# Multi-scale patch embedding, attention and top-2 expert feed-forward on sixteen sequences

A Trainium2 kernel in raw Bass, and a series of changes to it. Each change is traced through the code, then its result is given.

The kernel embeds patches of three sizes into 221 tokens per sequence, then runs layer norm, eight-head attention and a residual for each of 16 sequences, with routed expert feed-forward work for the first 1024 tokens. Each engine runs its own instruction stream, and the ScalarE and VectorE loops over `c` from -2 to 16 keep several sequences and expert rounds in flight. TensorE writes the PSUM tensors `s_ps`, `m_ps` and `e_ps`; ScalarE and VectorE drain them into SBUF, GpSimd does small arithmetic, scatters and weight fetches, and the sync queue loads and stores. The three banks of `m_ps` are reused by many steps, so named semaphores with running counts order every producer, consumer and reuse. The last token tile has only `N1` = 93 rows, and the 221 tokens are padded to 224 columns for the 32×32 block transposes.

## The inputs

The reference program's inputs, by name, type and shape:

~~~text
x: float32 [16, 512, 128]
L0_tok_W0: float32 [128, 1024]
L0_tok_b0: float32 [128]
L0_tok_pos0: float32 [1, 127, 128]
L0_tok_W1: float32 [128, 2048]
L0_tok_b1: float32 [128]
L0_tok_pos1: float32 [1, 63, 128]
L0_tok_W2: float32 [128, 4096]
L0_tok_b2: float32 [128]
L0_tok_pos2: float32 [1, 31, 128]
L0_tok_scale_emb: float32 [3, 128]
L0_attn_w_qkv: float32 [384, 128]
L0_attn_w_agg: float32 [128, 128]
L0_attn_b_agg: float32 [128]
L0_ffn_expert_weights: float32 [1024, 2]
L0_ffn_expert_indices: int32 [1024, 2]
L0_ffn_w1: float32 [8, 128, 512]
L0_ffn_w2: float32 [8, 512, 128]
~~~

## The kernel

This version passes the check below. Parts that the changes do not touch are left out, as marked.

~~~python
from contextlib import ExitStack
import concourse.bass as bass
from concourse import mybir
F32 = mybir.dt.float32
F32R = mybir.dt.float32r
I32 = mybir.dt.int32
U32 = mybir.dt.uint32
ALU = mybir.AluOpType
ACT = mybir.ActivationFunctionType
AX_X = mybir.AxisListType.X
P = 128
BATCH, CTX = 16, 512
PATCHES = (8, 16, 32)
N_SCALE = tuple((CTX - p) // (p // 2) + 1 for p in PATCHES)
N_AT = (0, N_SCALE[0], N_SCALE[0] + N_SCALE[1])
N = sum(N_SCALE)
N0, N1 = P, N - P
TILE_N = (N0, N1)
NE = N + 1
NB = -(-N // 32)
TAPS = sum(PATCHES)
TAP_AT = (0, PATCHES[0], PATCHES[0] + PATCHES[1])
GROUP = 8
GROUPS = BATCH // GROUP
HEADS, DH = 8, 16
HALF = HEADS // 2
EPS = 1e-5
PHASES = 4
T_FFN, TOP_K, EXPERTS, FFN = 1024, 2, 8, 512
FC = FFN // P
N_TILES = T_FFN * TOP_K // P + EXPERTS - 1
FFN_B = -(-T_FFN // N)
FJ = 2 * FFN_B
COLS = FJ * TOP_K
def ffn_rows(b, t):
    return max(0, min(TILE_N[t], T_FFN - N * b - P * t))
FFN_TILES = [(b, t) for b in range(FFN_B) for t in range(2) if ffn_rows(b, t)]
def table(b, t):
    return FFN_B * t + b
ROW = 132
ID = P
E0 = 7
ROUND_TILES = (3, 3, 3, 3, 3, 3, 3, 2)
ROUNDS = len(ROUND_TILES)
ROUND = max(ROUND_TILES)
TILES_BEFORE = [sum(ROUND_TILES[:n]) for n in range(ROUNDS + 1)]
assert TILES_BEFORE[-1] == N_TILES
WT_PARTS = ((0, 4), (4, 8), (8, 16), (16, 24), (24, 32), (32, 40), (40, 48), (48, 56))
X_SUBS = (1, 1)
X_PARTS = tuple((g, 0, 128 * m, 128 * m + 128) for g in range(GROUPS) for m in range(4))
UNITS = tuple(u for g in range(GROUPS) for u in (
    (0, g, ((0, 63, 0, 8),)), (0, g, ((63, 64, 0, 8),)), (1, g, ((0, 63, 0, 8),)), (2, g, ((0, 31, 0, 8),))))
FIRST = 4
UNIT_AT = {0: 0, 1: 127, 2: 190}
PLAN = {-2: (0, 14, 0, 0, 0), -1: (2, 5, 0, 0, 3), 0: (0, 12, 2, 5, 5), 1: (0, 12, 2, 5, 5), 2: (4, 8, 2, 5, 5),
        3: (0, 14, 4, 7, 7), 4: (6, 8, 4, 7, 7), 5: (6, 8, 4, 7, 7)}
KEEP = {}
C_IDENT, C_TRI, C_ONES, C_IOTA = 0, P, 2 * P, 3 * P
C_THR = C_IOTA + COLS * EXPERTS
C_LT = C_THR + P
C_TILE = C_LT + 64
C_SGN = C_TILE + N_TILES * EXPERTS
C_LOW = C_SGN + 1
C_IDS = C_LOW + 1
C_SEL = C_IDS + COLS
C_END = C_SEL + 2 * P
def piece_cols(piece):
    return piece[1] * piece[3]
def steps_of(u):
    scale, g, pieces = UNITS[u]
    return [(u, k, i, c) for i in range(len(pieces)) for k in range(3) for c in range(PATCHES[scale])]
LEFT = [s for u in range(FIRST, len(UNITS)) for s in steps_of(u)]
# ... lines 73 to 84 left out
UNIT_ENDS = unit_ends()
def units_for(b):
    return 1 + max(u for u, (scale, g, pieces) in enumerate(UNITS)
                   if any(GROUP * g + p[2] <= b < GROUP * g + p[2] + p[3] for p in pieces))
def w_parts_for(scale):
    return 1 + max(n for n, (lo, hi) in enumerate(WT_PARTS) if lo < TAP_AT[scale] + PATCHES[scale])
def x_parts_for(scale, g, piece):
    first, n, b0, nb = piece
    end = (first + n - 1) * (PATCHES[scale] // 2) + PATCHES[scale]
    size = GROUP // X_SUBS[g]
    subs = range(b0 // size, (b0 + nb - 1) // size + 1)
    return 1 + max(m for m, (gg, sub, lo, hi) in enumerate(X_PARTS) if gg == g and sub in subs and lo < end)
def build(nc, x0, x1, wt, pos, bias, wqkv, wagg, bagg, consts, ew, ei, w1, w2, z0, out):
    with ExitStack() as ctx:
        def sb(name, shape, dt=F32):
            return ctx.enter_context(nc.sbuf_tensor(name, shape, dt))
        def sem(name):
            return ctx.enter_context(nc.semaphore(name))
# ... lines 103 to 107 left out
        bagg_sb = sb("bagg_sb", [P, P])
        c_sb = sb("c_sb", [P, C_END])
        sel_r = sb("sel_r", [P, 2, P], F32R)
        ident_r = sb("ident_r", [P, P], F32R)
        hT = sb("hT", [P, GROUPS, GROUP, N])
        h_sb = sb("h_sb", [P, 2, P])
        hb = sb("hb", [P, 4, 2, P])
        stats = sb("stats", [P, 2, 6])
        mv = sb("mv", [P, 2, 2])
        var_eps = sb("var_eps", [P, 2])
        rstd = sb("rstd", [P, 2])
        eps_t = sb("eps_t", [P, 2])
        mhalf_t = sb("mhalf_t", [P, 2])
        z_sb = sb("z_sb", [P, 2, P])
        zT = sb("zT", [P, N])
        q_a = sb("q_a", [P, 2, 2, NE], F32R)
        k_hi = sb("k_hi", [P, 2, 2, NE], F32R)
        k_lo = sb("k_lo", [P, 2, 2, NE], F32R)
        v_aug = sb("v_aug", [P, 2, 2, HEADS, 32])
        nmax = sb("nmax", [P, 2, HALF, 32], F32R)
        nmaxT = sb("nmaxT", [P, NE], F32R)
        probs = sb("probs", [P, 2, HALF, 2, NE])
        warm = {ACT.Exp: sb("warm_exp", [P, 1]), ACT.Gelu: sb("warm_gelu", [P, 1])}
        o_tok = sb("o_tok", [P, 2, NB, 32])
        rden = sb("rden", [P, 2, NB])
        o_sb = sb("o_sb", [P, NB, 2, DH])
        o_T = sb("o_T", [P, NB * 32])
        h1 = sb("h1", [P, 2, 2, P])
        h1k = sb("h1k", [P, FFN_B, 2, P])
        ew_sb = sb("ew_sb", [P, FJ, TOP_K])
        idx_u = sb("idx_u", [P, N_TILES], U32)
        counts = sb("counts", [P, 2, COLS, EXPERTS])
        ei_sb = sb("ei_sb", [P, FJ, TOP_K], I32)
        ei_f = sb("ei_f", [P, COLS])
        onehot = sb("onehot", [P, COLS, EXPERTS])
        ahead = [sb(f"ahead{i}", [P, 16 + COLS, EXPERTS]) for i in range(2)]
        rank = sb("rank", [P, COLS, EXPERTS])
        cmp_t = sb("cmp_t", [P, EXPERTS, 16])
        tiles_e = sb("tiles_e", [P, EXPERTS])
        lt_t = sb("lt_t", [P, EXPERTS, EXPERTS])
# ... lines 148 to 161 left out
        def x_shape(g):
            return [P, X_SUBS[g], PHASES, CTX // PHASES, GROUP // X_SUBS[g]]
        with nc.sbuf_tensor("x_raw0", x_shape(0), F32) as x_raw0, \
                nc.sbuf_tensor("x_hi0", x_shape(0), F32R) as x_hi0, \
                nc.sbuf_tensor("x_raw1", x_shape(1), F32) as x_raw1, \
                nc.sbuf_tensor("x_hi1", x_shape(1), F32R) as x_hi1, \
                nc.sbuf_tensor("w_raw", [P, TAPS, P], F32) as w_raw, \
                nc.sbuf_tensor("w_hi", [P, TAPS, P], F32R) as w_hi:
            pass
        with nc.sbuf_tensor("x_lo0", x_shape(0), F32R) as x_lo0, \
                nc.sbuf_tensor("x_gap0", x_shape(0), F32), \
                nc.sbuf_tensor("x_lo1", x_shape(1), F32R) as x_lo1, \
                nc.sbuf_tensor("x_gap1", x_shape(1), F32), \
                nc.sbuf_tensor("w_lo", [P, TAPS, P], F32R) as w_lo:
# ... lines 176 to 185 left out
        s_ps = ctx.enter_context(nc.psum_tensor("s_ps", [P, 4, 512], F32))
        m_ps = ctx.enter_context(nc.psum_tensor("m_ps", [P, 3, 512], F32))
        e_ps = ctx.enter_context(nc.psum_tensor("e_ps", [P, 512], F32))
        z_dram = nc.dram_tensor("z_slots", (N_TILES * P, ROW), F32, kind="Internal").ap()
        y_dram = nc.dram_tensor("y_rows", (T_FFN * TOP_K + N_TILES * P, P), F32, kind="Internal").ap()
        ident = c_sb[:, C_IDENT:C_IDENT + P]
        consts_in, small_in = sem("consts_in"), sem("small_in")
        wqkv_in, agg_in = sem("wqkv_in"), sem("agg_in")
# ... lines 194 to 197 left out
        zero_set, z_cleared = sem("zero_set"), sem("z_cleared")
        pads_set, psum_set = sem("pads_set"), sem("psum_set")
        consts_r = sem("consts_r")
        comb_ready = sem("comb_ready")
        w_hi_ready, w_lo_ready = sem("w_hi_ready"), sem("w_lo_ready")
        x_hi_ready, x_lo_ready = sem("x_hi_ready"), sem("x_lo_ready")
        tok_done, hT_ready = sem("tok_done"), sem("hT_ready")
        h_turned, h_ready = sem("h_turned"), sem("h_ready")
        stats_ready, mv_ready = sem("stats_ready"), sem("mv_ready")
        eps_added, rstd_ready, hb_ready = sem("eps_added"), sem("rstd_ready"), sem("hb_ready")
        z_ready, z_turned, zT_ready = sem("z_ready"), sem("z_turned"), sem("zT_ready")
        q_done, k_done, v_done = sem("q_done"), sem("k_done"), sem("v_done")
        q_hi_ready, q_ready = sem("q_hi_ready"), sem("q_ready")
        k_hi_ready, k_ready, v_ready = sem("k_hi_ready"), sem("k_ready"), sem("v_ready")
        s1_done, max_ready = sem("s1_done"), sem("max_ready")
        max_placed, nmaxT_ready = sem("max_placed"), sem("nmaxT_ready")
        s2_done, probs_ready = sem("s2_done"), sem("probs_ready")
        pv_done, o_tok_ready = sem("pv_done"), sem("o_tok_ready")
        rden_ready, o_ready, oT_ready = sem("rden_ready"), sem("o_ready"), sem("oT_ready")
        agg_done, h1_ready = sem("agg_done"), sem("h1_ready")
        stored = [sem(f"stored{i}") for i in range(2)]
        route = sem("route")
        onehot_ready, counted, counts_ready, routed = (
            sem("onehot_ready"), sem("counted"), sem("counts_ready"), sem("routed"))
        stats2_ready, mv2_ready = sem("stats2_ready"), sem("mv2_ready")
        eps2_added, rstd2_ready, z2_ready = sem("eps2_added"), sem("rstd2_ready"), sem("z2_ready")
        z2_twice, idx_ready = sem("z2_twice"), sem("idx_ready")
        y_in = [sem(f"y_in{t}") for t in range(2)]
        scattered = [sem(f"scattered{i}") for i in range(2)]
        zs_in, zs_turned, zsT_ready = sem("zs_in"), sem("zs_turned"), sem("zsT_ready")
        w1_ready, hid_done, hidT_ready = sem("w1_ready"), sem("hid_done"), sem("hidT_ready")
        y_done, y_ready, y_out = sem("y_done"), sem("y_ready"), sem("y_out")
        combined, final_out = sem("combined"), sem("final_out")
        block = ctx.enter_context(nc.Block())
        @block.sync
        def _(sp):
            def load_wt(n):
                lo, hi = WT_PARTS[n]
                sp.dma_start(w_raw[:, lo:hi], wt[:, lo:hi]).then_inc(wt_in[n], 16)
            def load_x(m):
                g, sub, lo, hi = X_PARTS[m]
                ms = slice(lo // PHASES, hi // PHASES)
                sp.dma_start(x_raw[g][:, sub, :, ms], x_of[g][:, sub, :, ms]).then_inc(x_in[m], 16)
# ... lines 241 to 252 left out
            sp.dma_start(ei_sb[:], ei).then_inc(idx_in, 16)
            sp.dma_start(c_sb[:], consts).then_inc(consts_in, 16)
            load_wt(6)
            load_wt(7)
# ... lines 257 to 268 left out
            def store_h1(b):
                sp.wait_ge(h1_ready, b + 1)
                sp.dma_start(out[b][0:N0, :], h1[:, b % 2, 0, :]).then_inc(stored[b % 2], 16)
                sp.dma_start(out[b][N0:N, :], h1[0:N1, b % 2, 1, :]).then_inc(stored[b % 2], 16)
            def load_zs(n):
                if n:
                    sp.wait_ge(zs_turned, n)
                    sp.wait_ge(idx_ready, n)
                sp.dma_start(zs[:, 0:ROUND_TILES[n], :],
                             z_dram[TILES_BEFORE[n] * P:TILES_BEFORE[n + 1] * P, :].rearrange("(i p) d -> p i d", p=P)
                             ).then_inc(zs_in, 16)
# ... lines 280 to 305 left out
                        sp.dma_start(out[0:FFN_B].rearrange("b n d -> n b d")[P * t:P * t + TILE_N[t]],
                                     h1k[0:TILE_N[t], :, t, :]).then_inc(final_out, 16)
                if c > FFN_B:
                    store_h1(c - 1)
            sp.wait_ge(final_out, 32)
            for i in range(2):
                sp.wait_ge(stored[i], 32 * len([b for b in range(FFN_B, BATCH) if b % 2 == i]))
        @block.gpsimd
        def _(pool):
            g = nc.gpsimd
            g.memset(zero[:], 0.0).then_inc(zero_set, 1)
            g.memset(eps_t[:], EPS)
            g.memset(mhalf_t[:], -0.5)
            for part in (q_a, k_hi, k_lo):
                g.memset(part[:, :, :, N:NE].bitcast(F32), 0.0)
            g.memset(nmax[:].bitcast(F32), 0.0)
            g.memset(z2[:], 0.0)
            g.memset(v_aug[:], 0.0).then_inc(pads_set, 1)
            pool.wait_ge(pads_set, 1)
            g.memset(v_aug[:, :, :, :, DH:DH + 1], 1.0).then_inc(pads_set, 1)
            def stage1(b):
                if b == 0:
                    pool.wait_ge(agg_in, 32)
                pool.wait_ge(mv_ready, b * 2 + 2)
                g.tensor_tensor(var_eps[:], mv[:, :, 1], eps_t[:], ALU.add).then_inc(eps_added, 1)
                pool.wait_ge(eps_added, b + 1)
                g.tensor_tensor(rstd[:], var_eps[:], mhalf_t[:], ALU.pow).then_inc(rstd_ready, 1)
                pool.wait_ge(h_ready, b + 1)
                if b > 3:
                    pool.wait_ge(h1_ready, b - 3)
                g.tensor_tensor(hb[:, b % 4], h_sb[:], bagg_sb[:].unsqueeze(1).to_broadcast([P, 2, P]),
                                ALU.add).then_inc(hb_ready, 1)
            def ffn_rstd(b):
                pool.wait_ge(mv2_ready, 2 * b + 2)
                g.tensor_tensor(var_eps2[:], mv2[:, :, 1], eps_t[:], ALU.add).then_inc(eps2_added, 1)
                pool.wait_ge(eps2_added, b + 1)
                g.tensor_tensor(rstd2[:], var_eps2[:], mhalf_t[:], ALU.pow).then_inc(rstd2_ready, 1)
            def scatter(b):
# ... lines 344 to 348 left out
                g.tensor_copy(z[:, :, 1, 0:P], z[:, :, 0, 0:P]).then_inc(z2_twice, 1)
                ids = c_sb[:, C_IDS:C_IDS + COLS].rearrange("p (t b k) -> p t b k", t=2, k=TOP_K)
                g.tensor_copy(z[:, :, :, ID], ids[:, :, b, :]).then_inc(z2_twice, 1)
                pool.wait_ge(z2_twice, 2 * b + 2)
# ... lines 353 to 359 left out
            def scatter_y(n):
                if not 0 <= n < ROUNDS:
                    return
                pool.wait_ge(y_ready, n + 1)
                pool.wait_ge(idx_ready, n + 1)
                for i in range(ROUND_TILES[n]):
                    at = TILES_BEFORE[n] + i
                    g.indirect_dma_start(y_dram, bass.IndirectOffsetOnAxis(ap=idx_u[:, at:at + 1], axis=0),
                                         y_sb[:, i, :], None).then_inc(y_out, 16)
            def fetch_w1(n, lo, hi):
                if not 0 <= n < ROUNDS:
                    return
                for i in range(lo, min(hi, ROUND_TILES[n])):
                    e = pool.value_load(te_i[0:1, TILES_BEFORE[n] + i:TILES_BEFORE[n] + i + 1],
                                        min_val=0, max_val=EXPERTS - 1)
                    if n:
                        pool.wait_ge(hid_done, TILES_BEFORE[n - 1] + i + 1)
                    g.tensor_copy(w1_now[:, i, :],
                                  w1_sb[:, bass.ds(e, 1), :].rearrange("p a f -> p (a f)")).then_inc(w1_ready, 1)
# ... lines 379 to 392 left out
        def _(act):
            s = nc.scalar
            def h_copy(b):
                act.wait_ge(h_turned, b + 1)
                if b:
                    act.wait_ge(hb_ready, b)
                    act.wait_ge(z_ready, 2 * b)
                s.copy(h_sb[:], m_ps[:, 1, 0:2 * P].rearrange("p (t d) -> p t d", t=2)).then_inc(h_ready, 1)
            def zT_copy(b):
                act.wait_ge(z_turned, b + 1)
                s.copy(zT[:], m_ps[:, 2, 0:N]).then_inc(zT_ready, 1)
            def q_high(b):
                act.wait_ge(q_done, b + 1)
                s.activation(q_a[:, b % 2, :, 0:N], m_ps[:, 0, 0:2 * N].rearrange("p (u n) -> p u n", u=2),
                             ACT.Copy, scale=c_sb[:, C_SGN:C_SGN + 1]).then_inc(q_hi_ready, 1)
            def k_high(b):
                act.wait_ge(k_done, b + 1)
                s.copy(k_hi[:, b % 2, :, 0:N],
                       m_ps[:, 1, 0:2 * N].rearrange("p (u n) -> p u n", u=2)).then_inc(k_hi_ready, 1)
            def nmaxT_copy(b):
                act.wait_ge(max_placed, b + 1)
                s.copy(nmaxT[:], m_ps[:, 2, 0:NE]).then_inc(nmaxT_ready, 1)
            def exps(b, blk):
                n = TILE_N[blk]
                act.wait_ge(s2_done, 2 * b + blk + 1)
                for f in range(2):
                    s.activation(probs[0:n, blk, 2 * f:2 * f + 2].rearrange("p t u n -> p t (u n)"),
                                 s_ps[0:n, 2 * f:2 * f + 2, 0:2 * NE], ACT.Exp,
                                 scale=DH ** -0.5).then_inc(probs_ready, 1)
            def gelu(n, i):
                if not (0 <= n < ROUNDS and i < ROUND_TILES[n]):
                    return
                act.wait_ge(hid_done, TILES_BEFORE[n] + i + 1)
                s.activation(hidT[:, i].rearrange("p c s -> p (c s)"), e_ps[:] if i % 2 else m_ps[:, 1, :],
                             ACT.Gelu).then_inc(hidT_ready, 1)
            def load_table(func):
                s.activation(warm[func][:], c_sb[:, C_SGN:C_SGN + 1], func)
            def hi_w(n):
                lo, hi = WT_PARTS[n]
                act.wait_ge(wt_in[n], 16)
                s.copy(w_hi[:, lo:hi], w_raw[:, lo:hi]).then_inc(w_hi_ready, 1)
            def hi_x(m):
                g, sub, lo, hi = X_PARTS[m]
                act.wait_ge(x_in[m], 16)
                ms = slice(lo // PHASES, hi // PHASES)
                s.copy(x_hi[g][:, sub, :, ms], x_raw[g][:, sub, :, ms]).then_inc(x_hi_ready, 1)
            def counts_copy():
                act.wait_ge(counted, 2)
                s.copy(counts[:].rearrange("p a c e -> p (a c e)"),
                       e_ps[:, 0:2 * COLS * EXPERTS]).then_inc(counts_ready, 1)
            hi_w(0)
            hi_x(0)
            hi_x(1)
            hi_w(1)
# ... lines 447 to 453 left out
            hi_w(7)
            counts_copy()
            hi_x(4)
            hi_x(5)
            hi_x(6)
            hi_x(7)
            act.wait_ge(consts_in, 16)
            load_table(ACT.Exp)
            act.wait_ge(pads_set, 1)
            for c in range(-2, BATCH + 1):
                n = c - E0
                experts = 0 <= n < ROUNDS
                if 0 <= c + 1 < BATCH:
                    zT_copy(c + 1)
                if experts:
                    load_table(ACT.Gelu)
                gelu(n, 0)
                gelu(n, 1)
                gelu(n, 2)
                if 0 <= c + 1 < BATCH:
                    q_high(c + 1)
                gelu(n, 3)
                if c + 2 < BATCH:
                    h_copy(c + 2)
                if experts:
                    load_table(ACT.Exp)
                if 0 <= c < BATCH:
                    nmaxT_copy(c)
                    exps(c, 0)
                if 0 <= c + 1 < BATCH:
                    k_high(c + 1)
                if 0 <= c < BATCH:
                    exps(c, 1)
        @block.vector
        def _(dve):
            v = nc.vector
            v.memset(m_ps[:], 1.0).then_inc(psum_set, 1)
            def hT_evac(u):
                scale, g, pieces = UNITS[u]
                bank = s_ps[:, u] if u < FIRST else e_ps
                dve.wait_ge(tok_done, u + 1)
                at = 0
                for i, (first, n, b0, nb) in enumerate(pieces):
                    a = UNIT_AT[scale] + first
                    size = GROUP // X_SUBS[g]
                    subs = max(1, nb // size)
                    ps = bank[:, at:at + n * nb].rearrange("p (s n b) -> p s b n", s=subs, n=n)
                    at += n * nb
                    ins = v.tensor_tensor(
                        hT[:, g, b0:b0 + nb, a:a + n].rearrange("p (s b) n -> p s b n", s=subs), ps,
                        comb[:, a:a + n].unsqueeze(1).unsqueeze(1).to_broadcast([P, subs, nb // subs, n]),
                        ALU.add)
                ins.then_inc(hT_ready, 1)
            def lo_w(n):
                lo, hi = WT_PARTS[n]
                dve.wait_ge(w_hi_ready, n + 1)
                v.tensor_tensor(w_lo[:, lo:hi], w_raw[:, lo:hi], w_hi[:, lo:hi].bitcast(F32),
                                ALU.subtract).then_inc(w_lo_ready, 1)
            def lo_x(m):
                g, sub, lo, hi = X_PARTS[m]
                dve.wait_ge(x_hi_ready, m + 1)
                ms = slice(lo // PHASES, hi // PHASES)
                v.tensor_tensor(x_lo[g][:, sub, :, ms], x_raw[g][:, sub, :, ms],
                                x_hi[g][:, sub, :, ms].bitcast(F32), ALU.subtract).then_inc(x_lo_ready, 1)
            steps = [0]
            def link(ins):
                steps[0] += 1
                ins.then_inc(route, 1)
                dve.wait_ge(route, steps[0])
            def prepare_consts():
                dve.wait_ge(consts_in, 16)
                v.tensor_copy(ident_r[:], ident).then_inc(consts_r, 1)
                v.tensor_copy(sel_r[:].rearrange("p u n -> p (u n)"), c_sb[:, C_SEL:C_END]).then_inc(consts_r, 1)
            def prepare_comb():
                dve.wait_ge(small_in, 32)
                for i in range(3):
                    cs = comb[:, N_AT[i]:N_AT[i] + N_SCALE[i]]
                    v.tensor_scalar(cs, cs, bias_sb[:, i:i + 1], bias_sb[:, 3 + i:4 + i], ALU.add,
                                    ALU.add).then_inc(comb_ready, 1)
                for a in ahead:
                    v.memset(a[:, 0:16, :], 0.0).then_inc(comb_ready, 1)
                dve.wait_ge(comb_ready, 5)
            def route_onehot():
                dve.wait_ge(idx_in, 16)
                link(v.tensor_copy(ei_f[:], ei_sb[:].rearrange("p j k -> p (j k)")))
                v.tensor_tensor(onehot[:], ei_f[:].unsqueeze(2).to_broadcast([P, COLS, EXPERTS]),
                                c_sb[:, C_IOTA:C_IOTA + COLS * EXPERTS].rearrange("p (c e) -> p c e", e=EXPERTS),
                                ALU.is_equal).then_inc(onehot_ready, 1)
            def route_ahead():
                dve.wait_ge(counts_ready, 1)
                link(v.tensor_copy(ahead[0][:, 16:], counts[:, 0]))
                at = 0
                for d in (1, 2, 4, 8, 16):
                    link(v.tensor_tensor(ahead[1 - at][:, 16:], ahead[at][:, 16:],
                                         ahead[at][:, 16 - d:16 + COLS - d], ALU.add))
                    at = 1 - at
            def route_tiles():
                total = ahead[1][:, 15 + COLS, :]
                link(v.tensor_tensor(cmp_t[:], total.unsqueeze(2).to_broadcast([P, EXPERTS, 16]),
                                     c_sb[:, C_THR:C_THR + P].rearrange("p (e m) -> p e m", m=16), ALU.is_gt))
                link(v.tensor_reduce(tiles_e[:], cmp_t[:], AX_X, ALU.add))
                link(v.tensor_tensor(lt_t[:], tiles_e[:].unsqueeze(1).to_broadcast([P, EXPERTS, EXPERTS]),
                                     c_sb[:, C_LT:C_LT + 64].rearrange("p (e f) -> p e f", f=EXPERTS), ALU.mult))
                link(v.tensor_reduce(base_e[:], lt_t[:], AX_X, ALU.add))
                link(v.tensor_tensor(end_e[:], base_e[:], tiles_e[:], ALU.add))
                link(v.tensor_scalar(base_s[:], base_e[:], float(P), None, ALU.mult))
            def route_slots():
                link(v.tensor_tensor(rank[:], ahead[1][:, 15:15 + COLS, :], counts[:, 1], ALU.add))
                link(v.tensor_tensor(rank[:], rank[:], base_s[:].unsqueeze(1).to_broadcast([P, COLS, EXPERTS]), ALU.add))
                v.tensor_tensor(te_t[:], end_e[:].unsqueeze(1).to_broadcast([P, N_TILES, EXPERTS]),
                                c_sb[:, C_TILE:C_TILE + N_TILES * EXPERTS].rearrange("p (i e) -> p i e", e=EXPERTS),
                                ALU.is_le)
                link(v.tensor_tensor(rank[:], rank[:], onehot[:], ALU.mult))
# ... lines 567 to 570 left out
            def ln_stats(b):
                dve.wait_ge(h_ready, b + 1)
                for t in range(2):
                    v.bn_stats(stats[:, t, :], h_sb[:, t, :]).then_inc(stats_ready, 1)
                dve.wait_ge(stats_ready, b * 2 + 2)
                for t in range(2):
                    v.bn_aggr(mv[:, t, :], stats[:, t, :]).then_inc(mv_ready, 1)
            def ln_z(b):
                dve.wait_ge(rstd_ready, b + 1)
                for t in range(2):
                    v.tensor_scalar(z_sb[:, t, :], h_sb[:, t, :], mv[:, t, 0:1], rstd[:, t:t + 1],
                                    ALU.subtract, ALU.mult).then_inc(z_ready, 1)
            def q_low(b):
                dve.wait_ge(q_hi_ready, b + 1)
                v.scalar_tensor_tensor(out=q_a[:, b % 2, :, 0:N],
                                       in0=m_ps[:, 0, 0:2 * N].rearrange("p (u n) -> p u n", u=2),
                                       scalar=c_sb[:, C_LOW:C_LOW + 1], in1=q_a[:, b % 2, :, 0:N].bitcast(F32),
                                       op0=ALU.mult, op1=ALU.add).then_inc(q_ready, 1)
            def k_low(b):
                dve.wait_ge(k_hi_ready, b + 1)
                v.tensor_tensor(k_lo[:, b % 2, :, 0:N], m_ps[:, 1, 0:2 * N].rearrange("p (u n) -> p u n", u=2),
                                k_hi[:, b % 2, :, 0:N].bitcast(F32), ALU.subtract).then_inc(k_ready, 1)
            def v_copy(b):
                dve.wait_ge(v_done, b + 1)
                if b < 2:
                    dve.wait_ge(pads_set, 2)
                v.tensor_copy(v_aug[:, b % 2, :, :, 0:DH],
                              m_ps[:, 0, 0:2 * P].rearrange("p (t h d) -> p t h d", t=2, h=HEADS)).then_inc(v_ready, 1)
            def maxima(b, blk):
                n = TILE_N[blk]
                dve.wait_ge(s1_done, 2 * b + blk + 1)
                for f in range(2):
                    src = s_ps[0:n, 2 * f:2 * f + 2, 0:2 * NE].rearrange("p t (u n) -> p t u n", u=2)[:, :, :, 0:N]
                    v.tensor_reduce(nmax[0:n, blk, 2 * f:2 * f + 2, 0:2], src, AX_X, ALU.max,
                                    negate=True).then_inc(max_ready, 1)
            def turn(b):
                dve.wait_ge(pv_done, b + 1)
                v.transpose(o_tok[:].rearrange("p r j i -> p (r j i)"),
                            m_ps[:, 0, 0:2 * NB * 32]).then_inc(o_tok_ready, 1)
            def norm(b):
                dve.wait_ge(o_tok_ready, b + 1)
                v.reciprocal(rden[:], o_tok[:, :, :, DH]).then_inc(rden_ready, 1)
                dve.wait_ge(rden_ready, b + 1)
                v.tensor_tensor(o_sb[:].rearrange("p j r d -> p r j d"), o_tok[:, :, :, 0:DH],
                                rden[:].unsqueeze(3).to_broadcast([P, 2, NB, DH]), ALU.mult).then_inc(o_ready, 1)
                dve.wait_ge(o_ready, b + 1)
                if b:
                    dve.wait_ge(agg_done, b)
                v.transpose(o_T[:], o_sb[:].rearrange("p j r d -> p (j r d)")).then_inc(oT_ready, 1)
            def residual(b):
                dve.wait_ge(agg_done, b + 1)
                dve.wait_ge(hb_ready, b + 1)
                if b < FFN_B:
                    dst = h1k[:, b]
                else:
                    dst = h1[:, b % 2]
                    if b - 2 >= FFN_B:
                        dve.wait_ge(stored[b % 2], 32 * ((b - FFN_B) // 2))
                v.tensor_tensor(dst, m_ps[:, 2, 0:2 * P].rearrange("p (t d) -> p t d", t=2),
                                hb[:, b % 4], ALU.add).then_inc(h1_ready, 1)
            def ffn_stats(b):
                dve.wait_ge(h1_ready, b + 1)
                for t in range(2):
                    v.bn_stats(stats2[:, t, :], h1k[:, b, t, :]).then_inc(stats2_ready, 1)
                dve.wait_ge(stats2_ready, 2 * b + 2)
                for t in range(2):
                    v.bn_aggr(mv2[:, t, :], stats2[:, t, :]).then_inc(mv2_ready, 1)
            def ffn_z(b):
                dve.wait_ge(rstd2_ready, b + 1)
                if b >= 2:
                    dve.wait_ge(scattered[b % 2], 16 * TOP_K * 2 * (b // 2))
                for t in range(2):
                    v.tensor_scalar(z2[:, b % 2, t, 0, 0:P], h1k[:, b, t, :], mv2[:, t, 0:1], rstd2[:, t:t + 1],
                                    ALU.subtract, ALU.mult).then_inc(z2_ready, 1)
# ... lines 645 to 655 left out
            def zsT_evac(n):
                if not 0 <= n < ROUNDS:
                    return
                m = ROUND_TILES[n]
                dve.wait_ge(zs_turned, n + 1)
                v.tensor_copy(zsT[:, 0:m, :].rearrange("p i s -> p (i s)"), e_ps[:, 0:m * P]).then_inc(zsT_ready, 1)
                v.tensor_copy(idx_u[:, TILES_BEFORE[n]:TILES_BEFORE[n + 1]], zs[:, 0:m, ID]).then_inc(idx_ready, 1)
            def y_evac(n):
                if not 0 <= n < ROUNDS:
                    return
                m = ROUND_TILES[n]
                dve.wait_ge(y_done, n + 1)
                if n:
                    dve.wait_ge(y_out, 16 * TILES_BEFORE[n])
                v.tensor_copy(y_sb[:, 0:m, :].rearrange("p i d -> p (i d)"), e_ps[:, 0:m * P]).then_inc(y_ready, 1)
# ... lines 671 to 687 left out
            hT_evac(2)
            route_ahead()
            route_tiles()
            route_slots()
            lo_x(4)
            lo_x(5)
            hT_evac(3)
            for c in range(-2, BATCH + 1):
                n = c - E0
                if 0 <= c < BATCH:
                    maxima(c, 0)
                if (c - 1, 1) in UNIT_ENDS:
                    hT_evac(UNIT_ENDS[(c - 1, 1)])
                if 0 <= c - 2 < FFN_B:
                    ffn_z(c - 2)
                if n == 0:
                    zsT_evac(0)
                if c - 1 >= 0:
                    turn(c - 1)
                y_evac(n - 1)
                if 0 <= c < BATCH:
                    maxima(c, 1)
                if (c, 0) in UNIT_ENDS:
                    hT_evac(UNIT_ENDS[(c, 0)])
                if c == BATCH:
                    combine(0)
                if c - 1 >= 0:
                    norm(c - 1)
                if n >= 0:
                    zsT_evac(n + 1)
                if 0 <= c + 1 < BATCH:
                    q_low(c + 1)
                if c + 2 < BATCH:
                    ln_stats(c + 2)
                if 0 <= c + 1 < BATCH:
                    k_low(c + 1)
# ... lines 724 to 737 left out
        def _(pe):
            def tok(u, k, i, c):
# ... lines 740 to 747 left out
                at = sum(piece_cols(p) for p in pieces[:i])
                bank = s_ps[:, u] if u < FIRST else e_ps
                ms = slice(m0, m0 + (n - 1) * step + 1, step)
                if subs == 1:
                    dst = bank[:, at:at + n * nb].rearrange("p (n b) -> p n b", n=n)
                    src = x_part[:, s0, c % PHASES, ms, :]
                else:
                    dst = bank[:, at:at + n * nb].rearrange("p (s n b) -> p s n b", s=subs, n=n)
                    src = x_part[:, s0:s0 + subs, c % PHASES, ms, :]
                mm = pe.matmul(dst, w_part[:, t, :], src,
# ... lines 758 to 771 left out
            def keep(much, done, count):
                if much:
                    pe.wait_ge(done, count)
                for _ in range(much):
                    pe.matmul(e_ps[:, 0:P], zero[:], zero[:], start=True, stop=True)
            left = list(LEFT)
            def tok_some(much):
                for _ in range(much):
                    u, k, i, c = left.pop(0)
                    if c == 0:
                        tok_waits(u, k, i)
                    tok(u, k, i, c)
            def h_turn(b):
                pe.wait_ge(hT_ready, units_for(b))
                if b >= 2:
                    pe.wait_ge(k_ready, b - 1)
                n = b - 2 - E0
                if 0 <= n < ROUNDS:
                    pe.wait_ge(hidT_ready, TILES_BEFORE[n] + (ROUND_TILES[n] - 1) // 2 * 2 + 1)
                h = hT[:, b // GROUP, b % GROUP]
                pe.transpose(m_ps[:, 1, 0:P], h[:, 0:N0], ident)
                pe.transpose(m_ps[0:N1, 1, P:2 * P], h[:, N0:N], ident).then_inc(h_turned, 1)
            def z_turn(b):
                pe.wait_ge(z_ready, b * 2 + 2)
                if b >= 3:
                    pe.wait_ge(h1_ready, b - 2)
                pe.transpose(m_ps[:, 2, 0:N0], z_sb[:, 0, :], ident)
                pe.transpose(m_ps[:, 2, N0:N], z_sb[0:N1, 1, :], ident[0:N1, 0:N1]).then_inc(z_turned, 1)
            def project_q(b):
                pe.wait_ge(zT_ready, b + 1)
                if b >= 2:
                    pe.wait_ge(o_tok_ready, b - 1)
                for u in range(2):
                    mm = pe.matmul(m_ps[:, 0, u * N:(u + 1) * N], wqkv_sb[:, u, :], zT[:], start=True, stop=True)
                mm.then_inc(q_done, 1)
            def project_k(b):
                if b + 1 < BATCH:
                    pe.wait_ge(h_ready, b + 2)
                else:
                    pe.wait_ge(hidT_ready, N_TILES - 1)
                for u in range(2):
                    mm = pe.matmul(m_ps[:, 1, u * N:(u + 1) * N], wqkv_sb[:, 2 + u, :], zT[:], start=True, stop=True)
                mm.then_inc(k_done, 1)
            def project_v(b):
                pe.wait_ge(q_ready, b + 1)
                pe.matmul(m_ps[:, 0, 0:P], zT[:, 0:N0], wqkv_sb[:, 4, :], start=True, stop=True)
                pe.matmul(m_ps[0:N1, 0, P:2 * P], zT[:, N0:N], wqkv_sb[:, 4, :], start=True,
                          stop=True).then_inc(v_done, 1)
            def four(dst, a, b, blk, u, start, stop):
                n = TILE_N[blk]
                for t in range(HALF):
                    rs = slice(32 * t, 32 * t + 32)
                    mm = pe.matmul(dst[0:n, t, u * NE:(u + 1) * NE], a[rs, u, P * blk:P * blk + n],
                                   b[rs, u, :], start=start, stop=stop)
                return mm
# ... lines 827 to 842 left out
            def place_max(b):
                pe.wait_ge(max_ready, b * 4 + 4)
                if b + 1 < BATCH:
                    pe.wait_ge(zT_ready, b + 2)
                else:
                    pe.wait_ge(h1_ready, b - 1)
                for blk in range(2):
                    n = TILE_N[blk]
                    w = P if blk == 0 else NE - P
                    mm = pe.matmul(m_ps[:, 2, P * blk:P * blk + w], nmax[0:n, blk].rearrange("p t r -> p (t r)"),
                                   ident_r[0:n, 0:w], start=True, stop=True)
                mm.then_inc(max_placed, 1)
            def s2_products(b, blk):
                q, kh, kl = q_a[:, b % 2], k_hi[:, b % 2], k_lo[:, b % 2]
                if blk == 0:
                    pe.wait_ge(max_ready, 4 * b + 4)
                else:
                    pe.wait_ge(probs_ready, 4 * b + 2)
                for u in range(2):
                    four(s_ps, kh, q, blk, u, u == 0, False)
                    four(s_ps, kl, q, blk, u, False, False)
            def s2_maxima(b, blk):
                n = TILE_N[blk]
                pe.wait_ge(nmaxT_ready, b + 1)
                for u in range(2):
                    for t in range(HALF):
                        rs = slice(32 * t, 32 * t + 32)
                        mm = pe.matmul(s_ps[0:n, t, u * NE:(u + 1) * NE], sel_r[rs, u, 0:n], nmaxT[rs, :],
                                       start=False, stop=(u == 1))
                mm.then_inc(s2_done, 1)
            def pv(b):
                pe.wait_ge(probs_ready, b * 4 + 4)
                pe.wait_ge(v_ready, min(b + 2, BATCH))
                for r in range(2):
                    bank = m_ps[:, 0, r * NB * 32:r * NB * 32 + N]
                    for blk in range(2):
                        n = TILE_N[blk]
                        for t in range(HALF):
                            mm = pe.matmul(bank[32 * t:32 * t + 32, :], v_aug[0:n, b % 2, blk, HALF * r + t, :],
                                           probs[0:n, blk, t, r, 0:N], start=(blk == 0), stop=(blk == 1))
                mm.then_inc(pv_done, 1)
            def aggregate(b):
                pe.wait_ge(oT_ready, b + 1)
                if b + 1 < BATCH:
                    pe.wait_ge(nmaxT_ready, b + 2)
                else:
                    pe.wait_ge(h1_ready, b)
                pe.matmul(m_ps[:, 2, 0:P], o_T[:, 0:N0], wagg_sb[:], start=True, stop=True)
                pe.matmul(m_ps[0:N1, 2, P:2 * P], o_T[:, N0:N], wagg_sb[:], start=True,
                          stop=True).then_inc(agg_done, 1)
            def zs_turn(n):
                if not 0 <= n < ROUNDS:
# ... lines 895 to 904 left out
            def hidden(n, i):
# ... lines 906 to 916 left out
                for c in range(FC):
                    mm = pe.matmul((e_ps if i % 2 else m_ps[:, 1])[:, c * P:(c + 1) * P],
                                   w1_now[:, i, c * P:(c + 1) * P], zsT[:, i, :], start=True, stop=True)
                mm.then_inc(hid_done, 1)
# ... lines 921 to 938 left out
            for u in range(FIRST):
                for s in steps_of(u):
                    if s[3] == 0:
                        tok_waits(*s[0:3])
                        if u == 3 and s[1:3] == (0, 0):
# ... lines 944 to 946 left out
                            for i, at in enumerate((C_ONES, C_TRI)):
                                pe.matmul(e_ps[:, i * cols:(i + 1) * cols], c_sb[:, at:at + P], oh,
                                          start=True, stop=True).then_inc(counted, 1)
                    tok(*s)
            pe.wait_ge(consts_r, 2)
            pe.wait_ge(psum_set, 1)
            pe.wait_ge(wqkv_in, 16)
            pe.wait_ge(agg_in, 32)
# ... lines 955 to 1011 left out
def constants(np):
# ... lines 1013 to 1016 left out
    c[:, C_IOTA:C_IOTA + COLS * EXPERTS] = np.tile(np.arange(EXPERTS), COLS)
    c[:, C_THR:C_THR + P] = np.tile(np.arange(16) * P, EXPERTS)
    c[:, C_LT:C_LT + 64] = np.tril(np.ones((EXPERTS, EXPERTS)), -1).reshape(-1)
    c[:, C_TILE:C_TILE + N_TILES * EXPERTS] = np.repeat(np.arange(N_TILES), EXPERTS)
    lower = np.arange(P) % 32 >= DH
    c[:, C_SGN] = np.where(lower, -1.0, 1.0)
    c[:, C_LOW] = np.where(lower, 1.0, 0.0)
    for b, t in FFN_TILES:
# ... lines 1025 to 1031 left out
def by_table(np, a, rest):
    out = np.full((P, FJ, TOP_K), rest, a.dtype)
    for b, t in FFN_TILES:
        n, at = ffn_rows(b, t), N * b + P * t
        out[0:n, table(b, t)] = a[at:at + n]
    return out
def free_slots(np):
    rows = np.zeros((N_TILES * P, ROW), np.float32)
    rows[:, ID] = T_FFN * TOP_K + np.arange(N_TILES * P)
    return rows
def kernel(**inputs):
# ... lines 1043 to 1069 left out
    aps = [nc.dram_tensor(k, v.shape, mybir.dt.from_np(v.dtype), kind="ExternalInput").ap() for k, v in arrays.items()]
    out = nc.dram_tensor("out", (BATCH, N, P), F32, kind="ExternalOutput").ap()
# ... lines 1072 to 1075 left out
~~~

## The check

Each version is built for the chip and then run in the instruction-level simulator with its race detector on. The run must end, and the outputs must be finite and agree with the reference within bounds. A version can fail by a data race (a PSUM bank conflict among them), a semaphore race, a deadlock, NaN or inf, wrong values, a read of memory that it has not written, or a refusal by the build. The simulator fills memory that was never written with NaN and refuses most reads of bytes that still belong to an earlier tile.

## Change 1, to the kernel above

This one passes the check and is taken as given; a later change starts from it.

~~~diff
--- before.py
+++ after.py
@@ -127,7 +127,8 @@
         nmax = sb("nmax", [P, 2, HALF, 32], F32R)
         nmaxT = sb("nmaxT", [P, NE], F32R)
         probs = sb("probs", [P, 2, HALF, 2, NE])
-        warm = {ACT.Exp: sb("warm_exp", [P, 1]), ACT.Gelu: sb("warm_gelu", [P, 1])}
+        o_raw = sb("o_raw", [P, 2, NB, 32])
+        warm = sb("warm", [P, 1])
         o_tok = sb("o_tok", [P, 2, NB, 32])
         rden = sb("rden", [P, 2, NB])
         o_sb = sb("o_sb", [P, NB, 2, DH])
@@ -212,7 +213,7 @@
         s1_done, max_ready = sem("s1_done"), sem("max_ready")
         max_placed, nmaxT_ready = sem("max_placed"), sem("nmaxT_ready")
         s2_done, probs_ready = sem("s2_done"), sem("probs_ready")
-        pv_done, o_tok_ready = sem("pv_done"), sem("o_tok_ready")
+        pv_done, o_raw_ready, o_tok_ready = sem("pv_done"), sem("o_raw_ready"), sem("o_tok_ready")
         rden_ready, o_ready, oT_ready = sem("rden_ready"), sem("o_ready"), sem("oT_ready")
         agg_done, h1_ready = sem("agg_done"), sem("h1_ready")
         stored = [sem(f"stored{i}") for i in range(2)]
@@ -320,6 +321,7 @@
                 g.memset(part[:, :, :, N:NE].bitcast(F32), 0.0)
             g.memset(nmax[:].bitcast(F32), 0.0)
             g.memset(z2[:], 0.0)
+            g.memset(o_raw[:], 1.0)
             g.memset(v_aug[:], 0.0).then_inc(pads_set, 1)
             pool.wait_ge(pads_set, 1)
             g.memset(v_aug[:, :, :, :, DH:DH + 1], 1.0).then_inc(pads_set, 1)
@@ -419,6 +421,12 @@
                     s.activation(probs[0:n, blk, 2 * f:2 * f + 2].rearrange("p t u n -> p t (u n)"),
                                  s_ps[0:n, 2 * f:2 * f + 2, 0:2 * NE], ACT.Exp,
                                  scale=DH ** -0.5).then_inc(probs_ready, 1)
+            def o_raw_copy(b):
+                act.wait_ge(pv_done, b + 1)
+                if b:
+                    act.wait_ge(o_tok_ready, b)
+                s.copy(o_raw[:].rearrange("p r j i -> p r (j i)")[:, :, 0:N],
+                       m_ps[:, 0, 0:2 * N].rearrange("p (r n) -> p r n", r=2)).then_inc(o_raw_ready, 1)
             def gelu(n, i):
                 if not (0 <= n < ROUNDS and i < ROUND_TILES[n]):
                     return
@@ -426,7 +434,7 @@
                 s.activation(hidT[:, i].rearrange("p c s -> p (c s)"), e_ps[:] if i % 2 else m_ps[:, 1, :],
                              ACT.Gelu).then_inc(hidT_ready, 1)
             def load_table(func):
-                s.activation(warm[func][:], c_sb[:, C_SGN:C_SGN + 1], func)
+                s.activation(warm[:], c_sb[:, C_SGN:C_SGN + 1], func)
             def hi_w(n):
                 lo, hi = WT_PARTS[n]
                 act.wait_ge(wt_in[n], 16)
@@ -468,6 +476,8 @@
                 if experts:
                     load_table(ACT.Gelu)
                 gelu(n, 0)
+                if c - 1 >= 0:
+                    o_raw_copy(c - 1)
                 gelu(n, 1)
                 gelu(n, 2)
                 if 0 <= c + 1 < BATCH:
@@ -487,7 +497,7 @@
         @block.vector
         def _(dve):
             v = nc.vector
-            v.memset(m_ps[:], 1.0).then_inc(psum_set, 1)
+            v.memset(m_ps[:], 0.0).then_inc(psum_set, 1)
             def hT_evac(u):
                 scale, g, pieces = UNITS[u]
                 bank = s_ps[:, u] if u < FIRST else e_ps
@@ -603,11 +613,10 @@
                     src = s_ps[0:n, 2 * f:2 * f + 2, 0:2 * NE].rearrange("p t (u n) -> p t u n", u=2)[:, :, :, 0:N]
                     v.tensor_reduce(nmax[0:n, blk, 2 * f:2 * f + 2, 0:2], src, AX_X, ALU.max,
                                     negate=True).then_inc(max_ready, 1)
-            def turn(b):
-                dve.wait_ge(pv_done, b + 1)
+            def norm(b):
+                dve.wait_ge(o_raw_ready, b + 1)
                 v.transpose(o_tok[:].rearrange("p r j i -> p (r j i)"),
-                            m_ps[:, 0, 0:2 * NB * 32]).then_inc(o_tok_ready, 1)
-            def norm(b):
+                            o_raw[:].rearrange("p r j i -> p (r j i)")).then_inc(o_tok_ready, 1)
                 dve.wait_ge(o_tok_ready, b + 1)
                 v.reciprocal(rden[:], o_tok[:, :, :, DH]).then_inc(rden_ready, 1)
                 dve.wait_ge(rden_ready, b + 1)
@@ -702,8 +711,6 @@
                     ffn_z(c - 2)
                 if n == 0:
                     zsT_evac(0)
-                if c - 1 >= 0:
-                    turn(c - 1)
                 y_evac(n - 1)
                 if 0 <= c < BATCH:
                     maxima(c, 1)
@@ -800,7 +807,7 @@
             def project_q(b):
                 pe.wait_ge(zT_ready, b + 1)
                 if b >= 2:
-                    pe.wait_ge(o_tok_ready, b - 1)
+                    pe.wait_ge(o_raw_ready, b - 1)
                 for u in range(2):
                     mm = pe.matmul(m_ps[:, 0, u * N:(u + 1) * N], wqkv_sb[:, u, :], zT[:], start=True, stop=True)
                 mm.then_inc(q_done, 1)
@@ -874,7 +881,7 @@
                 pe.wait_ge(probs_ready, b * 4 + 4)
                 pe.wait_ge(v_ready, min(b + 2, BATCH))
                 for r in range(2):
-                    bank = m_ps[:, 0, r * NB * 32:r * NB * 32 + N]
+                    bank = m_ps[:, 0, r * N:(r + 1) * N]
                     for blk in range(2):
                         n = TILE_N[blk]
                         for t in range(HALF):
~~~

## Change 2, to the kernel above

~~~diff
--- before.py
+++ after.py
@@ -127,7 +127,7 @@
         nmax = sb("nmax", [P, 2, HALF, 32], F32R)
         nmaxT = sb("nmaxT", [P, NE], F32R)
         probs = sb("probs", [P, 2, HALF, 2, NE])
-        warm = {ACT.Exp: sb("warm_exp", [P, 1]), ACT.Gelu: sb("warm_gelu", [P, 1])}
+        warm = sb("warm", [P, 1])
         o_tok = sb("o_tok", [P, 2, NB, 32])
         rden = sb("rden", [P, 2, NB])
         o_sb = sb("o_sb", [P, NB, 2, DH])
@@ -426,7 +426,7 @@
                 s.activation(hidT[:, i].rearrange("p c s -> p (c s)"), e_ps[:] if i % 2 else m_ps[:, 1, :],
                              ACT.Gelu).then_inc(hidT_ready, 1)
             def load_table(func):
-                s.activation(warm[func][:], c_sb[:, C_SGN:C_SGN + 1], func)
+                s.activation(warm[:], c_sb[:, C_SGN:C_SGN + 1], func)
             def hi_w(n):
                 lo, hi = WT_PARTS[n]
                 act.wait_ge(wt_in[n], 16)
~~~

The change replaces the two one-column buffers `warm_exp` and `warm_gelu` with a single buffer `warm`, which every `load_table` call now writes. Two things are to be checked: whether successive `load_table` writes to `warm` are ordered on ScalarE without a semaphore between them, and whether nothing reads `warm` or depends on the value a particular function left there.

Iterations c = 7 to 14 each issue a Gelu load and later an Exp load, all into `warm`. `load_table` carries no wait or increment, and the Trainium skill's page "ScalarE: Activation LUTs" says back-to-back ACTIVATEs overlap, so neighbouring semaphores must order the writes. From Exp to the next Gelu, `s2_products(c, 1)` waits for `exps(c, 0)`, and `exps(c, 1)` waits for its result. From Gelu to Exp, `h_copy(c + 2)` waits for `h_turn`, which waits on `hidT_ready` for `gelu(n, 2)`.

At c = 14 round 7 has two tiles and `c + 2 < BATCH` is false, so `gelu(n, 2)` and `h_copy` are absent. `gelu(7, 0)`, `gelu(7, 1)` and `q_high(15)` remain. The second hidden tile goes to `e_ps`, a bank `gelu(7, 0)` does not read. `project_q(15)` waits for `zT_copy(15)`, issued ahead of the Gelu load, and for `turn(13)`, whose `pv(13)` needs activations of iteration 13. No printed wait proves that load finished, so the Exp load's write to `warm` races with it.

No printed line reads `warm`, so a chip's outputs would be unharmed; the race detector's rule is what breaks.

Verdict: it fails with a data race.

Result: the version failed with a data race.

~~~text
RaceCondition: Single-core race (core 0)
WRITE(warm) without proper synchronization with prior op WRITE(warm) which is Activation instruction #186, but this WRITE is only synchronized with Activation instructions through #185.
Prior Instruction I-1210 : ACT Activation out=[dt.float32@warm_set:[[1, 128], [1, 1]]] in=[dt.float32@c_sb_set+920:[[1198, 128], [1, 1]], 0, 1, 0] func=ActivationFunctionType.Gelu 
Current Instruction I-1217 : ACT Activation out=[dt.float32@warm_set:[[1, 128], [1, 1]]] in=[dt.float32@c_sb_set+920:[[1198, 128], [1, 1]], 0, 1, 0] func=ActivationFunctionType.Exp 
~~~

## Change 3, on top of change 1

~~~diff
--- before.py
+++ after.py
@@ -497,7 +497,7 @@
         @block.vector
         def _(dve):
             v = nc.vector
-            v.memset(m_ps[:], 0.0).then_inc(psum_set, 1)
+            v.memset(m_ps[:], 1.0).then_inc(psum_set, 1)
             def hT_evac(u):
                 scale, g, pieces = UNITS[u]
                 bank = s_ps[:, u] if u < FIRST else e_ps
~~~

The change sets the initial value that the Vector engine writes over all of `m_ps` from 0.0 to 1.0. Two things are to be checked: whether the padding columns of `o_raw` that `norm` transposes and inverts get their value independently of `m_ps`, and whether rows past `N1` that `h_copy` and `residual` read before any matmul writes them stay out of the outputs.

`g.memset(o_raw[:], 1.0)` fills all 224 columns of both halves; `o_raw_copy` rewrites only 0:221. `norm` transposes all 224, so the divisors from columns 221 to 223 come from the GpSimd memset alone. The later `v_aug` memset raises `pads_set`. The skill's GPSIMD page says each core starts an instruction after its share of the previous one, so the count covers `o_raw`. ScalarE waits for it before its loop, and `o_raw_ready` carries it to `norm`. The 442 columns copied from bank 0 are all fresh from `pv`. The fill of `m_ps` reaches no divisor.

`h_turn` leaves rows 93 to 127 of columns 128:256 unwritten, and `h_copy` reads them. Until `project_k` writes that bank they hold the fill. At 1.0 a row has mean 1 and variance 0; `EPS` keeps `rstd` finite, and `ln_z` gives 0. `z_turn` takes `z_sb[0:N1, 1, :]`. In `residual`, the same rows of bank 2 hold `place_max` leftovers up to column 221 and the fill above that. `store_h1` stores `0:N1` and the final store `0:TILE_N[t]`, so no printed store takes these finite rows. `ffn_stats` and `ffn_z` also read them, just as in the first kernel, which passes with this fill.

Verdict: it passes the check.

Result: the version passed the check.

## Change 4, to the kernel above

~~~diff
--- before.py
+++ after.py
@@ -487,7 +487,7 @@
         @block.vector
         def _(dve):
             v = nc.vector
-            v.memset(m_ps[:], 1.0).then_inc(psum_set, 1)
+            v.memset(m_ps[:], 0.0).then_inc(psum_set, 1)
             def hT_evac(u):
                 scale, g, pieces = UNITS[u]
                 bank = s_ps[:, u] if u < FIRST else e_ps
~~~

The change sets the initial value that the Vector engine writes over all of `m_ps` from 1.0 to 0.0. Two things are to be checked: whether rows past `N1` that `h_copy` reads stay finite through `ln_stats` and `ln_z`, and whether the `m_ps` columns that `turn` reads and `pv` never writes give `norm` divisors that the check accepts.

`h_turn` writes columns 0:128 of bank 1 in full but 128:256 only in rows 0:93, while `h_copy` reads all 128 rows. Until `project_k` writes that bank, rows 93 to 127 hold the fill. At 0.0 their mean and variance are 0, `var_eps` is 1e-5, the power gives a finite `rstd`, and `ln_z` gives 0. `z_turn` takes `z_sb[0:N1, 1, :]`. This place holds.

`turn` reads bank 0 columns 0:448. `pv` writes 0:221 and 224:445. Columns 221 to 223 get data from `project_q`, whose second half covers 221:442, and in rows 0:93 from `project_v`. Columns 445 to 447 lie past that and past `project_v`'s 256, so they keep the fill. The skill's VectorE page gives 32×32 transpose blocks, so these columns land at partitions 32t + 29 to 32t + 31 with r = 1, j = 6. There `o_tok[:, :, :, DH]` is 0.0, and `v.reciprocal(rden[:], ...)` yields infinity in 4 × 3 = 12 places per sequence.

The products land in `o_T` columns 221 to 223, which `aggregate` does not read, so a chip's outputs would survive; `rden` itself is not finite.

Verdict: it produces NaN or inf.

Result: the version produced NaN or inf.

~~~text
NonfiniteError: rden has 192 nonfinite elements, 0.6696428571428571%
~~~
